# Grouped-query attention with rotary embedding and layer norm, then gated feed-forward

A Trainium2 kernel in Tile, and a series of changes to it. Each change is traced through the code, then its result is given.

The kernel projects each 128-row tile of `x` to queries, keys and values, applies the rotary embedding on GpSimd, and works through 16 units, one per batch and key/value head, in 16 steps each. In every step TensorE forms scores for the current unit and, while there is one, maxima scores for the next unit, ScalarE takes the exponentials, VectorE reduces the maxima, and `av` accumulates the previous step's probabilities in PSUM. The dictionary `beside` places the remaining work (turns, `normalise`, `qkv`, `project`, `norm1`) at fixed steps, and the whole section is issued in code order under `tc.manual_schedule()`. Pools give each tag a fixed number of slots, and a tile takes its slot at its first write, once the earlier holder's readers are done. After attention the attention pools still open are released and the feed-forward runs in four blocks of 512 tokens, with a second normalisation before the store.

## The inputs

The reference program's inputs, by name, type and shape:

~~~text
L0_attn_x: float32 [2, 1024, 512]
L0_attn_Wq: float32 [512, 512]
L0_attn_bq: float32 [512]
L0_attn_Wk: float32 [128, 512]
L0_attn_bk: float32 [128]
L0_attn_Wv: float32 [128, 512]
L0_attn_bv: float32 [128]
L0_attn_Wo: float32 [512, 512]
L0_attn_bo: float32 [512]
L0_ffn_gate_w: float32 [1408, 512]
L0_ffn_up_w: float32 [1408, 512]
L0_ffn_down_w: float32 [512, 1408]
L0_ffn_gate_s: float32 [1408]
L0_ffn_up_s: float32 [1408]
L0_ffn_down_s: float32 [512]
~~~

## The kernel

This version passes the check below.

~~~python
import math
import concourse.bass as bass
import concourse.tile as tile
from concourse import mybir
from concourse.masks import make_identity
F32 = mybir.dt.float32
AF = mybir.ActivationFunctionType
ALU = mybir.AluOpType
AX = mybir.AxisListType
PSUM = bass.MemoryType.PSUM
P = 128
B, T, D = 2, 1024, 512
HQ, HKV, HD = 32, 8, 16
G = HQ // HKV
E = 32
INTER = 1408
NT = T // P
NC = D // P
NF = INTER // P
W = D + 2 * HKV * HD
QK = D + HKV * HD
KV = D + HKV * HD
HALF = 512
NH = T // HALF
TH = HALF // P
SCALE = 1.0 / math.sqrt(HD)
EPS = 1e-5
TB = 512
NB = B * T // TB
TBT = TB // P
def attn_ffn_kernel(tc, x, wqkv, bqkv, wo, bo, rope, wg, wu, wd, gs, us, ds, out):
    nc = tc.nc
    def pool(name, bufs=1, **kw):
        return tc.alloc_tile_pool(name=name, bufs=bufs, **kw)
    base = pool("base")
    ident = base.tile([P, P], F32, name="ident")
    make_identity(nc, ident)
    epst = base.tile([P, 1], F32, name="epst")
    nc.vector.memset(epst, EPS)
    xr = []
    for b in range(B):
        xr_b = base.tile([P, NT, D], F32, name=f"xr{b}")
        xr.append(xr_b)
    dsb = base.tile([P, D], F32, name="dsb")
    gst = base.tile([P, NF], F32, name="gst")
    ust = base.tile([P, NF], F32, name="ust")
    ap1 = pool("ap1")
    ap2 = pool("ap2", 2)
    ap3 = pool("ap3", 3)
    qp1 = pool("qp1", side="right")
    qp2 = pool("qp2", 2, side="right")
    ps_a = pool("ps_a", 3, space=PSUM)
    ps_b = pool("ps_b", 3, space=PSUM)
    ps_v = pool("ps_v", 1, space=PSUM)
    ps_t = pool("ps_t", 1, space=PSUM)
    def load_x(b, t0, t1):
        nc.sync.dma_start(
            out=xr[b][:, t0:t1, :],
            in_=x[b, t0 * P : t1 * P, :].rearrange("(t p) d -> p t d", p=P),
        )
    wqkv_sb = qp1.tile([P, NC, W], F32, name="wqkv_sb")
    bqkv_sb = qp1.tile([P, W], F32, name="bqkv_sb")
    rope_sb = qp1.tile([P, NT, 2, HD], F32, name="rope_sb")
    rows = [qp1.tile([P, NT, W], F32, name=f"rows{b}") for b in range(B)]
    wo_sb = ap1.tile([P, NC, D], F32, name="wo_sb")
    bo_sb = ap1.tile([P, D], F32, name="bo_sb")
    load_x(0, 0, 1)
    for c in range(NC):
        nc.sync.dma_start(out=wqkv_sb[:, c, :], in_=wqkv[:, c, :])
    nc.sync.dma_start(out=bqkv_sb, in_=bqkv.to_broadcast([P, W]))
    nc.sync.dma_start(out=rope_sb, in_=rope)
    load_x(0, 1, 4)
    load_x(0, 4, 8)
    load_x(1, 0, 4)
    load_x(1, 4, 8)
    nc.sync.dma_start(out=wo_sb, in_=wo)
    nc.sync.dma_start(out=bo_sb, in_=bo.to_broadcast([P, D]))
    nc.sync.dma_start(out=dsb, in_=ds.to_broadcast([P, D]))
    nc.sync.dma_start(out=gst, in_=gs)
    nc.sync.dma_start(out=ust, in_=us)
    ka = ap1.tile([P, NT, G, E], F32, name="ka")
    nc.gpsimd.memset(ka, 1.0)
    qas, vas = [], []
    for i in range(2):
        qa = ap1.tile([P, NT, G, E], F32, name=f"qa{i}")
        nc.gpsimd.memset(qa, 0.0)
        qas.append(qa)
    for i in range(3):
        va = ap1.tile([P, NT, E], F32, name=f"va{i}")
        nc.gpsimd.memset(va, 1.0)
        vas.append(va)
    def transposed(src, dst):
        pt = ps_t.tile([P, 4, P], F32, tag="pt", name="pt")
        for c in range(4):
            nc.tensor.transpose(pt[:, c, :], src(c), ident)
        nc.scalar.copy(dst, pt)
    XT, AT = {}, {}
    def qkv_turn(b, t):
        XT[b, t] = qp2.tile([P, NC, P], F32, tag="xT", name="xT")
        transposed(lambda c: xr[b][:, t, c * P : (c + 1) * P], XT[b, t])
    def qkv(b, t):
        xT = XT.pop((b, t))
        raw = qp2.tile([P, W], F32, tag="raw", name="raw")
        for n0, n1 in ((0, D), (D, W)):
            pq = ps_a.tile([P, HALF], F32, tag="pa", name="pq")
            for c in range(NC):
                nc.tensor.matmul(
                    pq[:, 0 : n1 - n0],
                    xT[:, c, :],
                    wqkv_sb[:, c, n0:n1],
                    start=c == 0,
                    stop=c == NC - 1,
                )
            nc.vector.tensor_tensor(raw[:, n0:n1], pq[:, 0 : n1 - n0], bqkv_sb[:, n0:n1], ALU.add)
        nh = HQ + HKV
        heads = raw[:, 0:QK].rearrange("p (h d) -> p h d", d=HD)
        r1 = qp1.tile([P, nh, HD], F32, tag="r1", name="r1")
        r2 = qp1.tile([P, nh, HD], F32, tag="r2", name="r2")
        h2 = HD // 2
        nc.gpsimd.tensor_tensor(
            r1, heads, rope_sb[:, t, 0:1, :].to_broadcast([P, nh, HD]), ALU.mult
        )
        for to, fr in ((0, h2), (h2, 0)):
            nc.gpsimd.tensor_tensor(
                r2[:, :, to : to + h2],
                heads[:, :, fr : fr + h2],
                rope_sb[:, t, 1:2, to : to + h2].to_broadcast([P, nh, h2]),
                ALU.mult,
            )
        nc.gpsimd.tensor_tensor(
            rows[b][:, t, 0:QK],
            r1.rearrange("p h d -> p (h d)"),
            r2.rearrange("p h d -> p (h d)"),
            ALU.add,
        )
        nc.gpsimd.tensor_copy(rows[b][:, t, KV:W], raw[:, KV:W])
    units = [(b, g) for b in range(B) for g in range(HKV)]
    KT, QT, QBT, MX = {}, {}, {}, {}
    def prep_copies(u):
        b, g = units[u]
        nc.gpsimd.tensor_copy(
            ka[:, :, :, 0:HD],
            rows[b][:, :, D + g * HD : D + (g + 1) * HD].unsqueeze(2).to_broadcast([P, NT, G, HD]),
        )
        nc.gpsimd.tensor_copy(
            qas[u % 2][:, :, :, 0:HD],
            rows[b][:, :, g * G * HD : (g + 1) * G * HD].rearrange("p t (j d) -> p t j d", d=HD),
        )
        nc.gpsimd.tensor_copy(
            vas[u % 3][:, :, 0:HD], rows[b][:, :, KV + g * HD : KV + (g + 1) * HD]
        )
        KT[u] = ap3.tile([P, T], F32, tag="KT", name=f"KT{u}")
        QT[u] = ap2.tile([P, T], F32, tag="QT", name=f"QT{u}")
    def turned(rows_of, to, half):
        transposed(
            lambda c: rows_of[:, half * TH + c, :, :].rearrange("p j e -> p (j e)"),
            to[:, half * HALF : (half + 1) * HALF].rearrange("p (c n) -> p c n", n=P),
        )
    def max_pair(u, s, heads):
        t, half = divmod(s, NH)
        if u not in MX:
            MX[u] = ap2.tile([P, NT, G, NH], F32, tag="mx", name=f"mx{u}")
        made = []
        for j in heads:
            pa = ps_a.tile([P, HALF], F32, tag="pa", name="pa")
            nc.tensor.matmul(
                pa,
                QT[u][j * E : j * E + HD, t * P : (t + 1) * P],
                KT[u][j * E : j * E + HD, half * HALF : (half + 1) * HALF],
                start=True,
                stop=True,
            )
            made.append((j, pa))
        for j, pa in made:
            nc.vector.tensor_reduce(MX[u][:, t, j, half : half + 1], pa, AX.X, ALU.max)
    def max_rows(u, half):
        if half == 0:
            QBT[u] = ap2.tile([P, T], F32, tag="QBT", name=f"QBT{u}")
        ts = slice(half * TH, (half + 1) * TH)
        nc.vector.tensor_reduce(
            qas[u % 2][:, ts, :, HD], MX[u][:, ts, :, :], AX.X, ALU.max, negate=True
        )
    def exp_pair(u, s, heads, prob):
        qh, kc = divmod(s, NT)
        made = []
        for j in heads:
            pb = ps_b.tile([P, HALF], F32, tag="pb", name="pb")
            r = slice(j * E, j * E + HD + 1)
            nc.tensor.matmul(
                pb,
                KT[u][r, kc * P : (kc + 1) * P],
                QBT[u][r, qh * HALF : (qh + 1) * HALF],
                start=True,
                stop=True,
            )
            made.append((j, pb))
        for j, pb in made:
            nc.scalar.activation(prob[:, j, :], pb, AF.Exp, scale=SCALE)
    PV = {}
    def av(u, s, prob):
        qh, kc = divmod(s, NT)
        if kc == 0:
            PV[u, qh] = ps_v.tile([P, HALF], F32, tag="pv", name="pv")
        for j in range(G):
            nc.tensor.matmul(
                PV[u, qh][j * E : (j + 1) * E, :],
                vas[u % 3][:, kc, :],
                prob[:, j, :],
                start=kc == 0,
                stop=kc == NT - 1,
            )
        if kc == NT - 1:
            o = ap2.tile([P, HALF], F32, tag="o", name="o")
            nc.vector.tensor_copy(o, PV.pop((u, qh)))
            PV["o"] = (u, qh, o)
    ATT = {}
    def normalise():
        u, qh, o = PV.pop("o")
        b, g = units[u]
        if b not in ATT:
            ATT[b] = ap1.tile([P, NT, D], F32, tag="att", name=f"att{b}")
        pt = ps_t.tile([P, TH, P], F32, tag="pt", name="pt")
        for c in range(TH):
            nc.tensor.transpose(pt[:, c, :], o[:, c * P : (c + 1) * P], ident)
        pt = pt.rearrange("p c (j e) -> p c j e", e=E)
        rec = ap2.tile([P, TH, G], F32, tag="rec", name="rec")
        nc.vector.reciprocal(rec, pt[:, :, :, HD])
        nc.vector.tensor_tensor(
            ATT[b][:, qh * TH : (qh + 1) * TH, g * G * HD : (g + 1) * G * HD].rearrange(
                "p c (j d) -> p c j d", d=HD
            ),
            pt[:, :, :, 0:HD],
            rec.unsqueeze(3).to_broadcast([P, TH, G, HD]),
            ALU.mult,
        )
    def stats(mv_t, row, p):
        st = p.tile([P, 6], F32, tag="st", name="st")
        nc.vector.bn_stats(st, row)
        nc.vector.bn_aggr(mv_t, st)
    def rstd(mv, p, n):
        sd = p.tile([P, n], F32, tag="sd", name="sd")
        nc.scalar.activation(sd, mv[:, :, 1], AF.Sqrt, bias=epst)
        rs = p.tile([P, n], F32, tag="rs", name="rs")
        nc.vector.reciprocal(rs, sd)
        return rs
    MV = {}
    def residual_bias(b):
        nc.gpsimd.tensor_tensor(
            xr[b], xr[b], bo_sb.unsqueeze(1).to_broadcast([P, NT, D]), ALU.add
        )
    def project_turn(b, t):
        AT[b, t] = ap2.tile([P, NC, P], F32, tag="attT", name="attT")
        transposed(lambda c: ATT[b][:, t, c * P : (c + 1) * P], AT[b, t])
    def project(b, t):
        if b not in MV:
            MV[b] = ap2.tile([P, NT, 2], F32, tag="mv", name=f"mv{b}")
        attT = AT.pop((b, t))
        py = ps_a.tile([P, D], F32, tag="pa", name="py")
        for c in range(NC):
            nc.tensor.matmul(py, attT[:, c, :], wo_sb[:, c, :], start=c == 0, stop=c == NC - 1)
        nc.vector.tensor_tensor(xr[b][:, t, :], py, xr[b][:, t, :], ALU.add)
        stats(MV[b][:, t, :], xr[b][:, t, :], ap2)
    def norm1(b):
        rs = rstd(MV[b], ap2, NT)
        for t in range(NT):
            nc.vector.tensor_scalar(
                xr[b][:, t, :],
                xr[b][:, t, :],
                MV[b][:, t, 0:1],
                rs[:, t : t + 1],
                ALU.subtract,
                ALU.mult,
            )
    n_units = len(units)
    n_steps = NH * NT
    beside = {}
    def at(u, s, *calls):
        n = u * n_steps + s
        beside.setdefault(n, []).extend(calls)
    for u in range(n_units):
        if u:
            at(u, 0, lambda u=u: max_rows(u, 1))
            at(u, 1, normalise)
            at(u, 2, lambda u=u: turned(qas[u % 2], QBT[u], 1))
        at(u, 10, normalise)
        if u + 1 < n_units:
            at(u, NT, lambda u=u: max_rows(u + 1, 0))
            at(u, NT + 3, lambda u=u: turned(qas[(u + 1) % 2], QBT[u + 1], 0))
        if u + 2 < n_units:
            at(u, NT + 2, lambda u=u: prep_copies(u + 2))
            for half in range(NH):
                at(u, NT + 4 + 2 * half, lambda u=u, half=half: turned(ka, KT[u + 2], half))
                at(
                    u,
                    NT + 5 + 2 * half,
                    lambda u=u, half=half: turned(qas[u % 2], QT[u + 2], half),
                )
    for b in range(1, B):
        for t in range(NT):
            u, s = (b - 1) * HKV + 2 + t // 2, (3, 6)[t % 2]
            at(u, s, lambda b=b, t=t: qkv_turn(b, t))
            at(u, s + 1, lambda b=b, t=t: qkv(b, t))
        at((b - 1) * HKV + 6, 3, lambda b=b: residual_bias(b))
        for t in range(NT):
            at(b * HKV, t + 1, lambda b=b, t=t: project_turn(b - 1, t))
            at(b * HKV, t + 2, lambda b=b, t=t: project(b - 1, t))
        at(b * HKV, NT + 3, lambda b=b: norm1(b - 1))
    order = tc.manual_schedule()
    order.__enter__()
    qkv_turn(0, 0)
    for t in range(NT):
        if t + 1 < NT:
            qkv_turn(0, t + 1)
        qkv(0, t)
    residual_bias(0)
    for u in (0, 1):
        prep_copies(u)
        for half in range(NH):
            turned(ka, KT[u], half)
            turned(qas[u], QT[u], half)
        if u == 0:
            for s in range(n_steps):
                for heads in ((0, 1), (2, 3)):
                    max_pair(0, s, heads)
            for half in range(NH):
                max_rows(0, half)
                turned(qas[0], QBT[0], half)
    fp = wg_sb = wu_sb = None
    late = None
    for u in range(n_units):
        for s in range(n_steps):
            prob = ap2.tile([P, G, HALF], F32, tag="prob", name="prob")
            for i in range(2):
                exp_pair(u, s, (2 * i, 2 * i + 1), prob)
                if u + 1 < n_units:
                    max_pair(u + 1, s, (2 - 2 * i, 3 - 2 * i))
            if late is not None:
                av(*late)
            late = (u, s, prob)
            for f in beside.get(u * n_steps + s, ()):
                f()
        if u == n_units - 3:
            qp2.release()
            qp1.release()
            fp = pool("fp", side="right")
            wg_sb = fp.tile([P, NC, INTER], F32, name="wg_sb")
            wu_sb = fp.tile([P, NC, INTER], F32, name="wu_sb")
            for c in range(NC):
                nc.sync.dma_start(out=wg_sb[:, c, :], in_=wg[:, c, :])
                nc.sync.dma_start(out=wu_sb[:, c, :], in_=wu[:, c, :])
    av(*late)
    normalise()
    project_turn(B - 1, 0)
    for t in range(NT):
        if t + 1 < NT:
            project_turn(B - 1, t + 1)
        project(B - 1, t)
    norm1(B - 1)
    order.__exit__(None, None, None)
    for p in (ps_t, ps_v, ps_b, ps_a, ap3, ap2, ap1):
        p.release()
    fp1 = pool("fp1")
    fp2 = pool("fp2", 2)
    ps_g = pool("ps_g", 2, space=PSUM)
    ps_u = pool("ps_u", 2, space=PSUM)
    ps_d = pool("ps_d", 2, space=PSUM)
    ps_x = pool("ps_x", 2, space=PSUM)
    wd_sb = fp1.tile([P, NF, D], F32, name="wd_sb")
    nc.sync.dma_start(out=wd_sb, in_=wd)
    def tokens(n, t):
        i = n * TBT + t
        return xr[i // NT][:, i % NT, :]
    def ffn_in(n):
        x1T = fp2.tile([P, NC, TB], F32, tag="x1T", name="x1T")
        for t in range(TBT):
            px = ps_x.tile([P, NC, P], F32, tag="px", name="px")
            for c in range(NC):
                nc.tensor.transpose(px[:, c, :], tokens(n, t)[:, c * P : (c + 1) * P], ident)
            nc.vector.tensor_copy(x1T[:, :, t * P : (t + 1) * P], px)
        return x1T
    def ffn_hidden(x1T, h, f):
        pg = ps_g.tile([P, TB], F32, tag="pg", name="pg")
        pu = ps_u.tile([P, TB], F32, tag="pu", name="pu")
        for w, p in ((wg_sb, pg), (wu_sb, pu)):
            for c in range(NC):
                nc.tensor.matmul(
                    p, w[:, c, f * P : (f + 1) * P], x1T[:, c, :], start=c == 0, stop=c == NC - 1
                )
        sg = fp2.tile([P, TB], F32, tag="sg", name="sg")
        nc.scalar.activation(sg, pg, AF.Sigmoid, scale=gst[:, f : f + 1])
        gg = fp2.tile([P, TB], F32, tag="gg", name="gg")
        nc.vector.scalar_tensor_tensor(gg, pg, gst[:, f : f + 1], sg, ALU.mult, ALU.mult)
        nc.vector.scalar_tensor_tensor(h[:, f, :], pu, ust[:, f : f + 1], gg, ALU.mult, ALU.mult)
    def ffn_out(n, h):
        mv = fp2.tile([P, TBT, 2], F32, tag="mv2", name="mv2")
        for t in range(TBT):
            pd = ps_d.tile([P, D], F32, tag="pd", name="pd")
            for f in range(NF):
                nc.tensor.matmul(
                    pd, h[:, f, t * P : (t + 1) * P], wd_sb[:, f, :], start=f == 0, stop=f == NF - 1
                )
            y = fp2.tile([P, D], F32, tag="y", name="y")
            nc.vector.tensor_tensor(y, pd, dsb, ALU.mult)
            nc.vector.tensor_tensor(tokens(n, t), y, tokens(n, t), ALU.add)
            stats(mv[:, t, :], tokens(n, t), fp2)
        rs = rstd(mv, fp2, TBT)
        for t in range(TBT):
            yo = fp2.tile([P, D], F32, tag="yo", name="yo")
            nc.vector.tensor_scalar(
                yo, tokens(n, t), mv[:, t, 0:1], rs[:, t : t + 1], ALU.subtract, ALU.mult
            )
            i = n * TBT + t
            nc.sync.dma_start(out=out[i // NT, (i % NT) * P : (i % NT + 1) * P, :], in_=yo)
    before = None
    x1T = ffn_in(0)
    for n in range(NB):
        h = fp2.tile([P, NF, TB], F32, tag="h", name="h")
        for f in range(NF):
            ffn_hidden(x1T, h, f)
            if f == 1 and before is not None:
                ffn_out(*before)
        before = (n, h)
        if n + 1 < NB:
            x1T = ffn_in(n + 1)
    ffn_out(*before)
    for p in (ps_x, ps_d, ps_u, ps_g, fp2, fp1, fp, base):
        p.release()
def _laid_out(i):
    import numpy as np
    def chunks(w):
        wt = np.asarray(w).T
        return np.ascontiguousarray(wt.reshape(-1, P, wt.shape[1]).transpose(1, 0, 2))
    qkv = [np.asarray(i[f"L0_attn_{k}"]) for k in ("Wq", "Wk", "Wv")]
    bias = [np.asarray(i[f"L0_attn_{k}"]) for k in ("bq", "bk", "bv")]
    inv = (1.0 / np.float32(10000.0) ** (np.arange(0, HD, 2, dtype=np.float32) / np.float32(HD))).astype(
        np.float32
    )
    ang = np.arange(T, dtype=np.float32)[:, None] * inv[None, :]
    cos, sin = np.cos(ang), np.sin(ang)
    rope = np.stack([np.concatenate([cos, cos], 1), np.concatenate([-sin, sin], 1)], 1)
    rope = rope.astype(np.float32).reshape(NT, P, 2, HD).transpose(1, 0, 2, 3)
    return {
        "x": np.asarray(i["L0_attn_x"]),
        "wqkv": chunks(np.concatenate(qkv, 0)),
        "bqkv": np.concatenate(bias)[None, :],
        "wo": chunks(i["L0_attn_Wo"]),
        "bo": np.asarray(i["L0_attn_bo"])[None, :],
        "rope": rope,
        "wg": chunks(i["L0_ffn_gate_w"]),
        "wu": chunks(i["L0_ffn_up_w"]),
        "wd": chunks(i["L0_ffn_down_w"]),
        "gs": np.asarray(i["L0_ffn_gate_s"]).reshape(NF, P).T,
        "us": np.asarray(i["L0_ffn_up_s"]).reshape(NF, P).T,
        "ds": np.asarray(i["L0_ffn_down_s"])[None, :],
    }
def kernel(**inputs):
    import numpy as np
    import concourse.bacc as bacc
    from concourse.bass_utils import run_bass_kernel_spmd
    nc = bacc.Bacc("TRN2", target_bir_lowering=False, num_devices=1)
    arrays, args = {}, []
    for name, a in _laid_out(inputs).items():
        a = np.ascontiguousarray(a)
        arrays[f"in_{name}_dram"] = a
        args.append(
            nc.dram_tensor(f"in_{name}_dram", a.shape, mybir.dt.from_np(a.dtype), kind="ExternalInput").ap()
        )
    args.append(nc.dram_tensor("out_0_dram", (B, T, D), F32, kind="ExternalOutput").ap())
    with tile.TileContext(nc) as tc:
        attn_ffn_kernel(tc, *args)
    r = run_bass_kernel_spmd(nc, [arrays], core_ids=[0])
    return r.results[0]["out_0_dram"]
~~~

## The check

Each version is built for the chip and then run in the instruction-level simulator with its race detector on. The run must end, and the outputs must be finite and agree with the reference within bounds. A version can fail by a data race (a PSUM bank conflict among them), a semaphore race, a deadlock, NaN or inf, wrong values, a read of memory that it has not written, or a refusal by the build. The simulator fills memory that was never written with NaN and refuses most reads of bytes that still belong to an earlier tile. Tile gives a tile its slot at its first write; tiles of one tag take their slots in the order in which the code first writes them, while other ready work may be reordered; a deadlock over slots is found when the kernel is built.

## Change 1, to the kernel above

~~~diff
--- before.py
+++ after.py
@@ -282,10 +282,10 @@
             at(u, 0, lambda u=u: max_rows(u, 1))
             at(u, 1, normalise)
             at(u, 2, lambda u=u: turned(qas[u % 2], QBT[u], 1))
-        at(u, 10, normalise)
+        at(u, 9, normalise)
         if u + 1 < n_units:
             at(u, NT, lambda u=u: max_rows(u + 1, 0))
-            at(u, NT + 3, lambda u=u: turned(qas[(u + 1) % 2], QBT[u + 1], 0))
+            at(u, NT + 2, lambda u=u: turned(qas[(u + 1) % 2], QBT[u + 1], 0))
         if u + 2 < n_units:
             at(u, NT + 2, lambda u=u: prep_copies(u + 2))
             for half in range(NH):
@@ -302,9 +302,10 @@
             at(u, s + 1, lambda b=b, t=t: qkv(b, t))
         at((b - 1) * HKV + 6, 3, lambda b=b: residual_bias(b))
         for t in range(NT):
-            at(b * HKV, t + 1, lambda b=b, t=t: project_turn(b - 1, t))
-            at(b * HKV, t + 2, lambda b=b, t=t: project(b - 1, t))
-        at(b * HKV, NT + 3, lambda b=b: norm1(b - 1))
+            u, s = b * HKV + t // 4, (3, 4, 5, 6)[t % 4]
+            at(u, s, lambda b=b, t=t: project_turn(b - 1, t))
+            at(u, s + 1, lambda b=b, t=t: project(b - 1, t))
+        at(b * HKV + 1, 8, lambda b=b: norm1(b - 1))
     order = tc.manual_schedule()
     order.__enter__()
     qkv_turn(0, 0)
~~~

The change issues the second `normalise` and the first-half `QBT[u + 1]` turn one step earlier, and spreads `project_turn`, `project` and `norm1` of the previous batch over two units. Two things are to be checked: whether every `project_turn` read of `ATT[0]` is issued before `normalise` first writes `ATT[1]` in the single `att` slot, and whether `max_rows` has written the negated maxima that the `QBT[u + 1]` turn reads.

`project_turn` is the only reader of `ATT[0]`. The diff lists tiles 0 to 3 at steps 3 to 6 of unit 8 and tiles 4 to 7 at steps 3 to 6 of unit 9. Unit 8 opens batch 1, so the `tensor_tensor` of `normalise` at its step 9 is the first write of `ATT[1]`. Tag `att` has one slot, and `ATT[0]` holds it until unit 9's four turns have read it.

The section is issued in code order on each engine under `tc.manual_schedule()`, so later reductions stand behind that write. At step 10 `max_pair` fills two `pa` slots for heads (2, 3); heads (0, 1) take the third, and the fourth matmul waits. Unit 9's transposes stand behind that matmul on TensorE, so `ATT[0]` keeps its slot and the circle is closed.

`max_rows(u + 1, 0)` runs at step 8, after `max_pair` has covered steps 0 to 7, and the turn reads its column at step 10. That place holds, but the deadlock remains.

Verdict: it deadlocks.

Result: the version deadlocked.

~~~text
DeadlockException: Deadlock detected!
Tile att1_5441 (needed by I-5449, InstTensorTensor from kernel.py::228) is waiting for a slot of tag 'att' of pool 'ap1' (bufs=1); all of that tag's slots are held by att0_910.
Tile pa_5471 (needed by I-5472, InstMatmult from kernel.py::166) is waiting for a slot of tag 'pa' (without tag= or offset=, a tile's tag is its name) of pool 'ps_a' (bufs=3); all of that tag's slots are held by pa_5457, pa_5459, pa_5469.
If the tiles on a line above must be live at the same time, raise bufs= for their tag or give some of them another tag.
  line 470, in kernel: with tile.TileContext(nc) as tc:
~~~

## Change 2, to the kernel above

~~~diff
--- before.py
+++ after.py
@@ -114,8 +114,8 @@
             nc.vector.tensor_tensor(raw[:, n0:n1], pq[:, 0 : n1 - n0], bqkv_sb[:, n0:n1], ALU.add)
         nh = HQ + HKV
         heads = raw[:, 0:QK].rearrange("p (h d) -> p h d", d=HD)
-        r1 = qp1.tile([P, nh, HD], F32, tag="r1", name="r1")
-        r2 = qp1.tile([P, nh, HD], F32, tag="r2", name="r2")
+        r1 = qp2.tile([P, nh, HD], F32, tag="r1", name="r1")
+        r2 = qp2.tile([P, nh, HD], F32, tag="r2", name="r2")
         h2 = HD // 2
         nc.gpsimd.tensor_tensor(
             r1, heads, rope_sb[:, t, 0:1, :].to_broadcast([P, nh, HD]), ALU.mult
@@ -282,10 +282,10 @@
             at(u, 0, lambda u=u: max_rows(u, 1))
             at(u, 1, normalise)
             at(u, 2, lambda u=u: turned(qas[u % 2], QBT[u], 1))
-        at(u, 10, normalise)
+        at(u, 9, normalise)
         if u + 1 < n_units:
             at(u, NT, lambda u=u: max_rows(u + 1, 0))
-            at(u, NT + 3, lambda u=u: turned(qas[(u + 1) % 2], QBT[u + 1], 0))
+            at(u, NT + 2, lambda u=u: turned(qas[(u + 1) % 2], QBT[u + 1], 0))
         if u + 2 < n_units:
             at(u, NT + 2, lambda u=u: prep_copies(u + 2))
             for half in range(NH):
~~~

The change takes `r1` and `r2` from the two-slot pool `qp2` instead of `qp1`, and issues the second `normalise` and the first-half `QBT[u + 1]` turn one step earlier. Two things are to be checked: whether `av` has stored `PV["o"]` before `normalise` pops it at step 9, and whether all SBUF pools open together fit in a partition with two slots each for `r1` and `r2`.

At step 8 the loop calls `av(*late)` with the entry of step 7, so `kc` is 7, which is `NT - 1`, and `PV["o"]` is stored. The list for step 9 runs later, and its `normalise` pops that entry. The turn at step 10 likewise follows `max_rows(u + 1, 0)` at step 8. The moved calls hold.

Until the release after unit 13 six SBUF pools are open together. Per partition `base` takes 34.6 KiB, of which the two `xr` tiles are 32. `ap1` takes 41, with `att` at 16 and `wo_sb` at 8. `ap2` takes 40.9 over its two slots, `ap3` takes 12, and `qp1` without `r1` and `r2` still takes 64, of which `rows` is 48. That is 192.5 KiB.

The Trainium skill, "SBUF — State Buffer", gives about 208 KiB usable, so less than 15.5 KiB is left. `qp2` now holds `xT` 2, `raw` 3, `r1` 2.5 and `r2` 2.5 KiB, 10 in all, and two slots make 20 KiB. The pool `qp2` does not fit.

Verdict: the build refuses it.

Result: the version was refused by the build.

~~~text
ValueError: Not enough space for pool "qp2" with 20 kb per partition, max_allocated=0 in MemoryType.SB. There was 15.25 kb per partition left
  Pool allocated at kernel.py:34
  line 470, in kernel: attn_ffn_kernel(tc, *args)
  line 427, in attn_ffn_kernel: p.release()
~~~

## Change 3, to the kernel above

~~~diff
--- before.py
+++ after.py
@@ -302,9 +302,10 @@
             at(u, s + 1, lambda b=b, t=t: qkv(b, t))
         at((b - 1) * HKV + 6, 3, lambda b=b: residual_bias(b))
         for t in range(NT):
-            at(b * HKV, t + 1, lambda b=b, t=t: project_turn(b - 1, t))
-            at(b * HKV, t + 2, lambda b=b, t=t: project(b - 1, t))
-        at(b * HKV, NT + 3, lambda b=b: norm1(b - 1))
+            u, s = b * HKV + t // 4, (3, 4, 5, 6)[t % 4]
+            at(u, s, lambda b=b, t=t: project_turn(b - 1, t))
+            at(u, s + 1, lambda b=b, t=t: project(b - 1, t))
+        at(b * HKV + 1, 8, lambda b=b: norm1(b - 1))
     order = tc.manual_schedule()
     order.__enter__()
     qkv_turn(0, 0)
~~~

The change spreads `project_turn` and `project` of the previous batch over two units, four row tiles in each, and issues `norm1` at step 8 of the second unit. Two things are to be checked: whether `norm1` follows every `project` that writes `xr[0]` and `MV[0]`, and whether all `project_turn` reads of `ATT[0]` are issued before `normalise` first writes `ATT[1]` in the one `att` slot.

The last `project` of batch 0, row tile 7, is listed at step 7 of unit 9: `t // 4` is 1 and `(3, 4, 5, 6)[3]` plus one is 7. `norm1` stands at step 8 of that unit, so all eight updates of `xr[0]` and `MV[0]` come before it. This place holds.

`ATT[0]` is read for tiles 0 to 3 at steps 3 to 6 of unit 8 and for tiles 4 to 7 at steps 3 to 6 of unit 9. Unit 8 is the first of batch 1, and its `normalise` at step 10 first writes `ATT[1]`. Tag `att` has one slot, and four turns of `ATT[0]` are still to be issued, so that `tensor_tensor` waits and holds back every VectorE instruction after it.

At step 11 `max_pair` fills two `pa` slots for heads (2, 3), heads (0, 1) take the third, and the fourth matmul finds none. Unit 9's transposes follow it on TensorE. They need the matmul to pass, it needs a reduction, the reductions need the `att` slot, and that slot needs the transposes.

Verdict: it deadlocks.

Result: the version deadlocked.

~~~text
DeadlockException: Deadlock detected!
Tile att1_5470 (needed by I-5478, InstTensorTensor from kernel.py::228) is waiting for a slot of tag 'att' of pool 'ap1' (bufs=1); all of that tag's slots are held by att0_939.
Tile pa_5505 (needed by I-5506, InstMatmult from kernel.py::166) is waiting for a slot of tag 'pa' (without tag= or offset=, a tile's tag is its name) of pool 'ps_a' (bufs=3); all of that tag's slots are held by pa_5491, pa_5493, pa_5503.
If the tiles on a line above must be live at the same time, raise bufs= for their tag or give some of them another tag.
  line 470, in kernel: with tile.TileContext(nc) as tc:
~~~

## Change 4, to the kernel above

~~~diff
--- before.py
+++ after.py
@@ -282,10 +282,10 @@
             at(u, 0, lambda u=u: max_rows(u, 1))
             at(u, 1, normalise)
             at(u, 2, lambda u=u: turned(qas[u % 2], QBT[u], 1))
-        at(u, 10, normalise)
+        at(u, 9, normalise)
         if u + 1 < n_units:
             at(u, NT, lambda u=u: max_rows(u + 1, 0))
-            at(u, NT + 3, lambda u=u: turned(qas[(u + 1) % 2], QBT[u + 1], 0))
+            at(u, NT + 2, lambda u=u: turned(qas[(u + 1) % 2], QBT[u + 1], 0))
         if u + 2 < n_units:
             at(u, NT + 2, lambda u=u: prep_copies(u + 2))
             for half in range(NH):
~~~

The change issues the second `normalise` of each unit at step 9 instead of 10, and the first-half turn into `QBT[u + 1]` at step 10 instead of 11. Two things are to be checked: whether `av` has stored `PV["o"]` for the first query half before `normalise` pops it, and whether the turn reads `qas[(u + 1) % 2]` after `max_rows` has written it and before `prep_copies` rewrites that buffer.

Each step calls `av(*late)` with the previous step's entry and then runs its `beside` list. At step 8 the entry is step 7, so `kc` equals `NT - 1` and `PV["o"]` receives the first query half. `normalise` at step 9 pops it, and the next store comes only at step 0 of the following unit. In unit 8 this call also first writes `ATT[1]` in the single `att` slot; `project_turn` reads `ATT[0]` at steps `t + 1`, that is 1 to 8, so every read is issued before step 9.

`max_rows(u + 1, 0)` at step 8 writes column `HD` of `qas[(u + 1) % 2]` for row tiles 0 to 3, after `max_pair` has covered steps 0 to 7. The turn at step 10 reads those four tiles. `prep_copies(u + 2)` in the same step writes `qas[u % 2]`, the other buffer; the four row tiles being turned are next rewritten by `prep_copies(u + 3)` at step 10 of unit `u + 1`. `QBT` has two slots, and `QBT[u - 1]` had its last read in unit `u - 1`, so the turn finds one free.

Verdict: it passes the check.

Result: the version passed the check.

## Change 5, to the kernel above

~~~diff
--- before.py
+++ after.py
@@ -49,8 +49,8 @@
     ap3 = pool("ap3", 3)
     qp1 = pool("qp1", side="right")
     qp2 = pool("qp2", 2, side="right")
-    ps_a = pool("ps_a", 3, space=PSUM)
-    ps_b = pool("ps_b", 3, space=PSUM)
+    ps_a = pool("ps_a", 2, space=PSUM)
+    ps_b = pool("ps_b", 2, space=PSUM)
     ps_v = pool("ps_v", 1, space=PSUM)
     ps_t = pool("ps_t", 1, space=PSUM)
     def load_x(b, t0, t1):
~~~

The change reduces the PSUM pools `ps_a` and `ps_b` from three slots to two each. Two things are to be checked: whether the two `pb` tiles that `exp_pair` writes before its first activation can both hold a `ps_b` slot, and whether `max_pair`, `qkv` and `project`, which share tag `pa`, never need a `ps_a` slot whose release depends on work issued later.

`exp_pair` issues two matmuls into two `pb` tiles and then their two `AF.Exp` activations. A `pb` tile is 512 fp32, one PSUM bank, and `ps_b` now has two slots, so both tiles of a call fit. The next call needs the slots that those activations free, and they are already issued. Each activation needs its matmul and a `prob` slot; `prob` has two slots, and the tile of two steps earlier was read by `av` in the step before. Nothing here waits for later work.

`max_pair` also writes two `pa` tiles and then issues both `tensor_reduce` calls. `qkv` issues the bias add of one `pq` before writing the next, and `project` has one `py` followed by its residual add. No caller has more than two `pa` tiles unread, and none returns with a read unissued. VectorE's other work in between, such as `normalise`, reads results of code issued before it, and the first write of `ATT[1]` by `normalise`, at step 10 of unit 8, follows the last `project_turn` of batch 0 at step 8. Every release of a `ps_a` slot hangs on earlier code, and the four pools use 2 + 2 + 1 + 1 = 6 of 8 banks.

Verdict: it passes the check.

Result: the version passed the check.

## Change 6, to the kernel above

~~~diff
--- before.py
+++ after.py
@@ -146,6 +146,7 @@
             qas[u % 2][:, :, :, 0:HD],
             rows[b][:, :, g * G * HD : (g + 1) * G * HD].rearrange("p t (j d) -> p t j d", d=HD),
         )
+        nc.gpsimd.memset(qas[u % 2][:, :, :, HD : HD + 1], 0.0)
         nc.gpsimd.tensor_copy(
             vas[u % 3][:, :, 0:HD], rows[b][:, :, KV + g * HD : KV + (g + 1) * HD]
         )
@@ -165,8 +166,8 @@
             pa = ps_a.tile([P, HALF], F32, tag="pa", name="pa")
             nc.tensor.matmul(
                 pa,
-                QT[u][j * E : j * E + HD, t * P : (t + 1) * P],
-                KT[u][j * E : j * E + HD, half * HALF : (half + 1) * HALF],
+                QT[u][j * E : (j + 1) * E, t * P : (t + 1) * P],
+                KT[u][j * E : (j + 1) * E, half * HALF : (half + 1) * HALF],
                 start=True,
                 stop=True,
             )
@@ -185,7 +186,7 @@
         made = []
         for j in heads:
             pb = ps_b.tile([P, HALF], F32, tag="pb", name="pb")
-            r = slice(j * E, j * E + HD + 1)
+            r = slice(j * E, (j + 1) * E)
             nc.tensor.matmul(
                 pb,
                 KT[u][r, kc * P : (kc + 1) * P],
~~~

The change widens the contractions in `max_pair` and `exp_pair` to all `E` rows of a head and makes `prep_copies` zero column `HD` of `qas`. Two things are to be checked: whether that memset falls after the last turn of `QBT[u]` from the buffer and before the turns into `QT[u + 2]`, and whether rows `HD + 1` to `E - 1` of each head add exactly zero to both products.

`prep_copies(u + 2)` runs at step 10 of unit `u` and zeroes column `HD` of `qas[u % 2]`. The second half of `QBT[u]` was turned from that buffer at step 2, or before the loop for unit 0, and the turns into `QT[u + 2]` follow at steps 13 and 15. `max_rows(u + 2, 0)` writes the column again only at step 8 of unit `u + 1`. For units 0 and 1 `prep_copies(u)` directly precedes the turns into `QT[u]`. The memset therefore falls between the old use and the new one.

`ka` is set to 1.0 and each `qa` to 0.0 at the start. After that columns `HD + 1` to `E - 1` are never written, since `prep_copies` writes no column past `HD` and `max_rows` writes only `HD`. `turned` transposes all 4 × 32 columns, so all 128 partitions of `KT`, `QT` and `QBT` are written and finite.

Rows `HD + 1` to 31 then contribute 1 × 0 to both products. In `max_pair` row `HD` of `QT` is the new zero, so the maxima stay those of `HD` rows; in `exp_pair` that row of `QBT` is the negated maximum times 1, which the narrower slice already included.

Verdict: it passes the check.

Result: the version passed the check.
